# A change to a kernel

A Trainium2 kernel in raw Bass. Each change is traced through the code before it is run; then its result is given, and at the end why.

## The inputs

The reference program's inputs, by name, type and shape:

~~~text
x: float32 [32, 128, 128]
ctx_2048: float32 [32, 128, 256]
mask_BxS2_fk1: float32 [32, 128]
L0_xattn_W_src: float32 [256, 256]
L0_xattn_b_src: float32 [256]
L0_xattn_W_tgt: float32 [128, 128]
L0_xattn_b_tgt: float32 [128]
L0_xattn_W_out: float32 [128, 256]
L0_xattn_b_out: float32 [128]
L0_ffn_gate_w: float32 [8, 128]
L0_ffn_gate_b: float32 [8]
L0_ffn_w0: float32 [8, 256, 128]
L0_ffn_b0: float32 [8, 256]
L0_ffn_w1: float32 [8, 256, 128]
L0_ffn_b1: float32 [8, 256]
L0_ffn_w2: float32 [8, 128, 256]
L0_ffn_b2: float32 [8, 128]
~~~

## The kernel

This version passes the check below. Parts that the changes do not touch are left out, as marked.

~~~python
from contextlib import ExitStack
import concourse.bass as bass
from concourse import mybir
F32 = mybir.dt.float32
BF16 = mybir.dt.bfloat16
I32 = mybir.dt.int32
ALU = mybir.AluOpType
ACT = mybir.ActivationFunctionType
AX_X = mybir.AxisListType.X
P = 128
B, T, D, DS = 32, 128, 128, 256
HEADS, HD = 8, 16
HALF = HEADS // 2
# ... lines 14 to 37 stand in the diff
        engine.wait_ge(sem, count)
def live(b):
    return not isinstance(b, int) or 0 <= b < B
def stand(engine, waits_over):
# ... lines 42 to 48 stand in the diff
        def sem(name):
            return stack.enter_context(nc.semaphore(name))
        xres = sb("xres", [P, B, D])
        rows = sb("rows", [P, B, TOPK, RC])
        ctx = sb("ctx", [P, 4, 2, T])
        wat = sb("wat", [P, W_COLS])
        w01s = sb("w01s", [P, E * 2 * H])
        w2s = sb("w2s", [P, E * 2 * D])
        bias3 = sb("bias3", [P, BIASES], BF16)
# ... lines 58 to 63 stand in the diff
        keyb = sb("keyb", [P, B])
        gbias = sb("gbias", [P, E])
        con = sb("con", [P, C_COLS])
        idsb = sb("idsb", [P, B * TOPK], I32)
        ident_b = sb("ident_b", [P, P], BF16)
        tri_b = sb("tri_b", [P, P], BF16)
# ... lines 70 to 76 stand in the diff
        mv1 = sb("mv1", [P, 4, 2])
        ve1 = sb("ve1", [P, 4])
        rs1 = sb("rs1", [P, 4])
        st2 = sb("st2", [P, 2, 6])
        mv2 = sb("mv2", [P, 4, 2])
# ... lines 82 to 100 left out
        logits = sb("logits", [P, B, E])
        top = sb("top", [P, 2, GB])
        first = sb("first", [P, 2, GB])
        eqs = sb("eqs", [P, GB, E])
        hot = sb("hot", [P, 2, GB, E])
        lower = sb("lower", [P, GB, E])
# ... lines 107 to 113 stand in the diff
        rowinc = sb("rowinc", [P, E])
        counts = sb("counts", [P, 2 * E])
        place = sb("place", [P, E])
# ... lines 117 to 133 stand in the diff
        sorted_rows = nc.dram_tensor("sorted_rows", (TILES * P, RC), F32, kind="Internal").ap()
        expert_out = nc.dram_tensor("expert_out", (B * T * TOPK, D), F32, kind="Internal").ap()
        bank = [stack.enter_context(nc.psum_tensor(f"bank{i}", [P, 512], F32)) for i in range(8)]
        BK_XT, BK_KQ, BK_MAX, BK_SC, BK_PV, BK_TAIL = 0, 1, 2, 4, 6, 7
        ld_x = [sem(f"ld_x{i}") for i in range(4)]
        ld_w = sem("ld_w")
        ld_con = sem("ld_con")
        ld_small = sem("ld_small")
        ld_bias = sem("ld_bias")
        ld_mask = sem("ld_mask")
        ld_ew = sem("ld_ew")
        ld_ctx = [sem(f"ld_ctx{i}") for i in range(4)]
        blanked = sem("blanked")
        blank_ready = sem("blank_ready")
        bias_rows = sem("bias_rows")
        waits_over = sem("waits_over")
        su = sem("setup_vector")
        sg = sem("setup_gpsimd")
        pe_a, pe_b, pe_c, pe_d0, pe_d1, pe_e = (sem(f"pe_{k}") for k in (
            "xn_transposed", "kq", "v", "max0", "max1", "shift_transposed"))
        pe_f0, pe_f1, pe_g, pe_h, pe_i, pe_j, pe_k = (sem(f"pe_{k}") for k in (
            "scores0", "scores1", "weighted", "upd_transposed", "proj", "x2_transposed", "logits"))
        act_exp0, act_exp1, act_xnT, act_x2T, act_updT, act_v = (sem(f"act_{k}") for k in (
            "exp0", "exp1", "xnT", "x2T", "updT", "v"))
        dve_bn1, dve_agg1, dve_xn, dve_max, dve_mh, dve_mneg, dve_mT = (sem(f"dve_{k}") for k in (
            "bn1", "agg1", "xn", "max", "shift_high", "shift", "mT"))
        dve_k, dve_q, dve_rs, dve_upd, dve_x1, dve_bn2, dve_agg2, dve_x2n, dve_logit = (
            sem(f"dve_{k}") for k in ("k", "q", "rsum", "upd", "x1", "bn2", "agg2", "x2n", "logit"))
        pool_v1, pool_rs1, pool_v2, pool_rs2, pool_hm = (sem(f"pool_{k}") for k in (
            "var1", "rstd1", "var2", "rstd2", "headmask"))
        act_kq, act_rows = sem("act_kq_bf16"), sem("act_rows")
# ... lines 165 to 179 stand in the diff
                for u in range(U):
                    step(base + u, u)
        def run_attention(engine, step, after=None):
            for n in range(-4, U):
                step(n, n % U)
# ... lines 185 to 193 left out
        def _(sp):
            sp.dma_start(xres[:, 0:8, :], x[0:8].rearrange("b t d -> t b d")).then_inc(ld_x[0], 16)
            sp.dma_start(con[:], consts).then_inc(ld_con, 16)
            sp.dma_start(wat[:], w_attn).then_inc(ld_w, 16)
            def step(n, u):
                b = n + 4
                if live(b):
                    need(sp, pe_c, b - 3)
                    sp.dma_start(ctx[:, u], ctxT[bass.ds(b, 1)].rearrange("b p c s -> p (b c) s")).then_inc(
                        ld_ctx[u], 16)
            for n in range(-4, 0):
                step(n, n % U)
            for i in range(1, 4):
                sp.dma_start(xres[:, 8 * i:8 * i + 8, :],
# ... lines 208 to 213 stand in the diff
            def load_tile(i, r, q):
                need(sp, y_sent[r], 16 * q)
                sp.dma_start(xs[:, r, :], sorted_rows[bass.ds(i * P, P), :]).then_inc(ld_xs[r], 16)
            pairs = expert_out.rearrange("(b t k) d -> b t (k d)", b=B, k=TOPK)
            def load_pair(b, r):
# ... lines 219 to 245 stand in the diff
            act.dma_start(colsb[:], cols).then_inc(ld_small, 16)
            act.dma_start(gbias[:], gate_b.partition_broadcast(P)).then_inc(ld_small, 16)
            act.dma_start(idsb[:], ids).then_inc(ld_small, 16)
            act.dma_start(bias_f[:], biases).then_inc(ld_bias, 16)
            act.dma_start(maskr[:], mask_row.partition_broadcast(P)).then_inc(ld_mask, 16)
            act.wait_ge(su, 5)
            act.wait_ge(sg, 5)
            for k in range(3):
                act.dma_start(bias3[k:k + 1, :], bias_p[:, k, :]).then_inc(bias_rows, 16)
            act.wait_ge(blank_ready, 2)
            act.dma_start(sorted_rows.rearrange("(i p) c -> p i c", p=P),
                          blank[:].rearrange("p (i c) -> p i c", i=1).to_broadcast([P, TILES, RC])).then_inc(blanked, 16)
            act.wait_ge(su, 9)
            def step(n, u):
                if live(n):
                    p = u % 2
                    for half, (scored, done) in enumerate(((pe_f0, act_exp0), (pe_f1, act_exp1))):
                        need(act, scored, n + 1)
                        need(act, pe_g, n - 1)
                        stand(act, waits_over)
                        nc.scalar.activation(
                            attn[:, p, HALF * half:HALF * half + HALF, :],
                            bank[BK_SC + half][:].rearrange("p (h t) -> p h t", h=HALF), ACT.Exp,
                            bias=keyb[:, bass.ds(n, 1)], scale=HD ** -0.5).then_inc(done, 1)
# ... lines 270 to 273 left out
                if live(n - 2):
                    p = u % 2
                    need(act, dve_x2n, n - 1)
                    src = x2n[:, p, :].rearrange("p (o d) -> p o d", o=1).to_broadcast([P, TOPK, D])
                    nc.scalar.copy(rows[:, bass.ds(n - 2, 1), :, 0:D].rearrange("p b k d -> p (b k) d"),
                                   src).then_inc(act_rows, 1)
                if live(n - 1):
# ... lines 281 to 283 left out
                    nc.scalar.copy(updT[:, p, :], bank[BK_TAIL][:, 0:T]).then_inc(act_updT, 1)
                if live(n + 1):
# ... lines 286 to 288 left out
                    stand(act, waits_over)
                    nc.scalar.activation(vaug[:, p, :, 0:HD],
                                         bank[BK_PV][:, 0:D].rearrange("p (h d) -> p h d", h=HEADS),
                                         ACT.Identity, scale=colsb[:, bass.ds(n + 3, 1)]).then_inc(act_v, 1)
                if live(n + 2):
# ... lines 294 to 298 left out
                    nc.scalar.copy(q4b[:, p], q4[:, p]).then_inc(act_kq, 1)
            def transposed(n, u):
                if live(n + 2):
# ... lines 302 to 304 left out
                    nc.scalar.copy(xnT[:, r, :], bank[BK_XT][:, 0:T]).then_inc(act_xnT, 1)
                if live(n - 2):
                    p = u % 2
                    need(act, pe_j, n - 1)
                    need(act, pe_k, n - 3)
# ... lines 310 to 350 stand in the diff
        def _(pool):
            nc.gpsimd.memset(blank[:], 0.0).then_inc(blank_ready, 1)
            pool.wait_ge(blank_ready, 1)
            nc.gpsimd.memset(blank[:, D:D + 1].bitcast(I32), NOWHERE).then_inc(blank_ready, 1)
            nc.gpsimd.memset(bias3[:], 0.0).then_inc(sg, 1)
            nc.gpsimd.memset(mhalf[:], -0.5).then_inc(sg, 1)
            nc.gpsimd.memset(ones_b[:], 1.0).then_inc(sg, 1)
            nc.gpsimd.memset(mneg[:], 0.0).then_inc(sg, 1)
            nc.gpsimd.memset(vaug[:], 1.0).then_inc(sg, 1)
            nc.gpsimd.memset(onesf[:], 1.0).then_inc(sg, 1)
# ... lines 361 to 364 left out
            def rstd(done, v, agg, mv, ve, rs, c, r):
                need(pool, agg, c)
                stand(pool, waits_over)
                nc.gpsimd.tensor_scalar(ve[:, r:r + 1], mv[:, r, 1:2], EPS, None, ALU.add).then_inc(v, 1)
# ... lines 369 to 371 left out
            def step(n, u):
# ... lines 373 to 375 left out
                if live(n + 3):
                    need(pool, dve_q, n + 2)
                    stand(pool, waits_over)
                    mrow = maskr[:, bass.ds((n + 3) * T, T)].rearrange("p (o t) -> p o t", o=1)
                    nc.gpsimd.tensor_tensor(headmask[:, (u + 1) % 2], mrow.to_broadcast([P, HALF, T]), patt,
                                            ALU.mult).then_inc(pool_hm, 1)
# ... lines 382 to 411 stand in the diff
                nc.gpsimd.indirect_dma_start(
                    out=expert_out,
# ... lines 414 to 420 stand in the diff
            for i in range(TILES // R * R, TILES):
                send_y(i, i % R)
        @block.vector
        def _(dve):
            dve.wait_ge(ld_bias, 16)
            nc.vector.tensor_copy(bias_p[:, 0, :], bias_f[:]).then_inc(su, 1)
            dve.wait_ge(su, 1)
            nc.vector.tensor_tensor(bias_r[:, 0, :], bias_f[:], bias_p[:, 0, :], ALU.subtract).then_inc(su, 1)
# ... lines 429 to 431 left out
            nc.vector.tensor_tensor(bias_r[:, 1, :], bias_r[:, 0, :], bias_p[:, 1, :], ALU.subtract).then_inc(su, 1)
# ... lines 433 to 437 left out
            nc.vector.tensor_copy(row0_b[:], con[:, C_ROW0:C_ROW0 + 1].to_broadcast([P, P])).then_inc(su, 1)
# ... lines 439 to 441 left out
            nc.vector.tensor_scalar(maskb[:], maskr[:], 0.0, FAR, ALU.is_equal, ALU.mult).then_inc(su, 1)
            dve.wait_ge(ld_small, 48)
            nc.vector.tensor_scalar(keyb[:], colsb[:, 2:2 + B], 0.0, FAR, ALU.is_equal, ALU.mult).then_inc(su, 1)
# ... lines 445 to 448 left out
            def stats(b, v, bn, st):
                stand(dve, waits_over)
# ... lines 451 to 456 left out
            def step(n, u):
# ... lines 458 to 472 left out
                if live(n + 1):
                    for half, scored in enumerate((pe_d0, pe_d1)):
                        need(dve, scored, n + 2)
                        last = nc.vector.tensor_reduce(nmax[:, p1, HALF * half:HALF * half + HALF],
# ... lines 477 to 501 left out
                if live(n + 2):
# ... lines 503 to 505 left out
                    for half in range(2):
                        s = slice(64 * half, 64 * half + 64)
                        last = nc.vector.scalar_tensor_tensor(
                            kz[s, p2, half, :], bank[BK_KQ][s, 0:T], colsb[s, 0:1],
                            maskr[s, bass.ds((n + 2) * T, T)], ALU.add, ALU.mult)
                    last.then_inc(dve_k, 1)
                    need(dve, pool_hm, n + 3)
                    q = bank[BK_KQ][:, T:2 * T].rearrange("p (o t) -> p o t", o=1).to_broadcast([P, HALF, T])
                    nc.vector.scalar_tensor_tensor(q4[:, p2], q, colsb[:, 1:2], headmask[:, p2], ALU.add,
                                                   ALU.mult).then_inc(dve_q, 1)
                if live(n - 1):
# ... lines 517 to 519 left out
                    nc.vector.tensor_scalar(x2n[:, p1, :], batch(n - 1), mv2[:, s_1, 0:1], rs2[:, s_1:s_1 + 1],
                                            ALU.subtract, ALU.mult).then_inc(dve_x2n, 1)
                pv = bank[BK_PV][:, 0:HEADS * (HD + 1)].rearrange("p (h d) -> p h d", h=HEADS)
                if live(n):
                    need(dve, pe_g, n + 1)
                    nc.vector.reciprocal(rsum[:, p, :], pv[:, :, HD]).then_inc(dve_rs, 1)
                    need(dve, dve_rs, n + 1)
                    need(dve, pe_h, n - 1)
                    nc.vector.tensor_tensor(upd[:, p, :].rearrange("p (h d) -> p h d", h=HEADS), pv[:, :, 0:HD],
                                            rsum[:, p, :].rearrange("p (h o) -> p h o", o=1).to_broadcast(
                                                [P, HEADS, HD]), ALU.mult).then_inc(dve_upd, 1)
            steps = [0]
            def link(instruction):
                steps[0] += 1
                instruction.then_inc(route, 1)
# ... lines 535 to 561 stand in the diff
                nc.vector.tensor_copy(counts[:], src[:, 0:2 * E]).then_inc(counts_read, 1)
                dve.wait_ge(counts_read, g + 1)
                link(nc.vector.tensor_scalar(tiles_f[:], counts[:, E:2 * E], float(P - 1), None, ALU.add))
                link(nc.vector.tensor_copy(cnt_i[:], tiles_f[:]))
                link(nc.vector.tensor_scalar(cnt_i[:], cnt_i[:], P.bit_length() - 1, None, ALU.logical_shift_right))
                link(nc.vector.tensor_copy(tiles_f[:], cnt_i[:]))
                link(nc.vector.tensor_tensor_scan(tiles_inc[:], onesf[:, 0:E], tiles_f[:], 0.0, ALU.mult, ALU.add))
                link(nc.vector.tensor_tensor(place[:], tiles_inc[:], tiles_f[:], ALU.subtract))
                link(nc.vector.scalar_tensor_tensor(place[:], place[:], float(P), counts[:, 0:E], ALU.mult, ALU.add))
# ... lines 571 to 592 stand in the diff
                if n == ROUTE + 1:
                    choose(0, 1)
                    count(0)
                if n == ROUTE + 2:
# ... lines 597 to 606 left out
            loop_steps(dve, step, U, ROUTE)
            for n in range(ROUTE, ROUTE + U):
                step(n, n % U)
                after(n)
# ... lines 611 to 660 stand in the diff
            ident = con[:, C_IDENT:C_IDENT + P]
            pe.wait_ge(ld_con, 16)
            pe.wait_ge(ld_w, 16)
            pe.wait_ge(bias_rows, 48)
            pe.wait_ge(sg, 7)
            pe.wait_ge(su, 7)
            def mm(o, lhsT, rhs, start=True, stop=True):
                return nc.tensor.matmul(o, lhsT, rhs, start=start, stop=stop)
            def step(n, u):
# ... lines 670 to 673 left out
                if live(n + 2):
                    need(pe, dve_xn, n + 3)
                    need(pe, act_xnT, n + 2)
                    if isinstance(n, int) and n == ROUTE + 3:
                        pe.wait_ge(counts_read, 1)
                    nc.tensor.transpose(bank[BK_XT][:, 0:T], xn[:, u % 2, :], ident).then_inc(pe_a, 1)
                if live(n - 2):
                    need(pe, dve_x2n, n - 1)
                    need(pe, dve_mT, upto(n + 1))
                    nc.tensor.transpose(bank[BK_TAIL][:, 0:T], x2n[:, u % 2, :], ident).then_inc(pe_j, 1)
                if live(n):
                    scores(n, u, 1)
                if live(n - 2):
                    need(pe, act_x2T, n - 1)
                    mm(bank[BK_TAIL][:, 0:E], x2T[:, u % 2, :], wat[:, WG:WG + E]).then_inc(pe_k, 1)
                if live(n + 1):
# ... lines 690 to 692 left out
                    for half, done in enumerate((pe_d0, pe_d1)):
                        dst = bank[BK_MAX + half]
# ... lines 695 to 697 left out
                        for j in range(HALF):
                            last = mm(dst[:, j * T:j * T + T], q4b[:, p, j, :], kb[:, p, half, :], start=False,
# ... lines 700 to 705 left out
                if live(n + 1):
# ... lines 707 to 711 left out
                    dst = bank[BK_PV][:, 0:D]
# ... lines 713 to 715 left out
                if live(n - 1):
                    dst = bank[BK_TAIL][:, 0:D]
# ... lines 718 to 742 left out
            def weighted(n, p, half):
                need(pe, (act_exp0, act_exp1)[half], n + 1)
                for h in range(HALF * half, HALF * half + HALF):
                    last = mm(bank[BK_PV][:, h * (HD + 1):(h + 1) * (HD + 1)], attn[:, p, h, :], vaug[:, p, h, :])
                if half == 1:
                    last.then_inc(pe_g, 1)
            def scores(n, u, half):
                p = u % 2
                dst = bank[BK_SC + half]
# ... lines 752 to 755 left out
                for j in range(HALF):
                    last = mm(dst[:, j * T:j * T + T], sel_b[:, HALF * half + j, :], mT[:, p, :], start=False, stop=j == HALF - 1)
                last.then_inc((pe_f0, pe_f1)[half], 1)
            def count(g, dst):
                pe.wait_ge(counts_in, g + 1)
                mm(dst[:, 0:E], tri_b[:], rowsum_b[:])
                mm(dst[:, E:2 * E], ones_b[:], rowsum_b[:]).then_inc(counted, 1)
            def after(n):
                if n == ROUTE + 2:
# ... lines 765 to 817 stand in the diff
    import concourse.bacc as bacc
    from concourse.bass_utils import run_bass_kernel_spmd
    def get(name):
        return np.asarray(inputs[name])
    def c(a):
        return np.ascontiguousarray(a)
    x, context, mask = get("x"), get("ctx_2048"), get("mask_BxS2_fk1")
    w_src, w_tgt, w_out = get("L0_xattn_W_src"), get("L0_xattn_W_tgt"), get("L0_xattn_W_out")
    b_src = get("L0_xattn_b_src")
    ctxT = c(context.transpose(0, 2, 1).reshape(B, 2, P, T).transpose(0, 2, 1, 3))
    wkT, wvT = w_src[:D].T.reshape(2, P, D), w_src[D:].T.reshape(2, P, D)
    woT = w_out.T.reshape(2, P, D)
# ... lines 830 to 837 stand in the diff
    consts = np.zeros((P, C_COLS), np.float32)
    consts[:, C_IDENT:C_IDENT + P] = np.eye(P)
    consts[:, C_TRI:C_TRI + P] = p[:, None] < p[None, :]
    consts[:, C_PATT:C_PATT + HALF] = (p % 64 // HD)[:, None] == np.arange(HALF)[None, :]
    consts[:, C_SEL:C_SEL + HEADS] = (p // 64 * HALF + p % HALF)[:, None] == np.arange(HEADS)[None, :]
    consts[:, C_ROW0] = p == 0
    consts[:, C_REV:C_REV + E] = E - np.arange(E)[None, :]
    consts[:, C_TILE:C_TILE + GT] = np.arange(GT)[None, :]
# ... lines 846 to 852 stand in the diff
    handles = {k: nc.dram_tensor(k, v.shape, mybir.dt.from_np(v.dtype), kind="ExternalInput").ap()
               for k, v in arrays.items()}
    out = nc.dram_tensor("out", (B, T, D), F32, kind="ExternalOutput").ap()
    build(nc, *handles.values(), out)
    r = run_bass_kernel_spmd(nc, [arrays], core_ids=[0])
    return r.results[0]["out"]
~~~

## The check

Each version is built for the chip and then run in the instruction-level simulator with its race detector on. The run must end, and the outputs must be finite and agree with the reference within bounds. A version can fail by a data race, a semaphore race, a deadlock, NaN or inf, wrong values, a read of memory that it has not written, or a refusal by the build. The simulator fills memory that was never written with NaN and refuses most reads of bytes that still belong to an earlier tile. The race detector takes semaphore waits and drains, with what follows from them, as order. Queue order serves between TensorE's matmuls and transposes, except in the row-tile case below; on another engine it does not order a compute instruction's write after an earlier compute instruction's read, whatever the distance. It also counts as data races, when nothing orders them, two engines on one PSUM bank and 32-partition quadrant, reads included; two matmuls from different row tiles of one tiling mode into one bank and quadrant; and two Pool instructions in which different Q7 cores both read or both write the same 16 partitions, the cores being counted from each operand's start partition. A wait on an engine's compute instruction covers its earlier compute instructions. Most reads of SBUF or PSUM bytes last written under another tensor's name are refused, padding included.

## Change 1, to the kernel above

~~~diff
--- before.py
+++ after.py
@@ -14,24 +14,27 @@
 E, H, TOPK = 8, 256, 2
 EPS = 1e-5
 FAR = -1.0e30
-GROUPS = 2
-GB = B // GROUPS
-GT = GB * T * TOPK // P + E - 1
-TILES = GROUPS * GT
+GROUPS = ((0, 19), (19, 13))
+GB = max(size for _, size in GROUPS)
+GTILES = [size * T * TOPK // P + E - 1 for _, size in GROUPS]
+GT = max(GTILES)
+TILES = sum(GTILES)
 RC = D + 2
 NOWHERE = 1 << 20
 U = 4
 R = 8
-ROUTE = GB + U
+ROUTE = 20
 COMBINE = 7
-assert GB == 2 * R and GT < (COMBINE - 1) * R and COMBINE * R + GB < TILES
-assert ROUTE % U == 0 and B % U == 0
+TURNS_SENT = -(-(TOPK * GROUPS[1][1] + 5) // R)
+PREP = 4
+assert GTILES[0] < (COMBINE - 1) * R and COMBINE * R + GROUPS[0][1] < TILES and PREP < R
+assert ROUTE % U == 0 and B % U == 0 and ROUTE - 2 >= GROUPS[0][1] - 1
 WK, WV, WQ, WO, WG = 0, 2 * D, 4 * D, 5 * D, 7 * D
 W_COLS = 7 * D + E
 C_IDENT, C_TRI, C_PATT, C_SEL = 0, P, 2 * P, 2 * P + HALF
 C_ROW0, C_REV, C_TILE = C_SEL + HEADS, C_SEL + HEADS + 1, C_SEL + HEADS + 1 + E
 C_COLS = C_TILE + GT
-BV, BO, B01, B2 = 0, D, 2 * D, 2 * D + E * 2 * H
+BV, BO, B2 = 0, D, 2 * D
 BIASES = B2 + E * D
 def need(engine, sem, count):
     if not isinstance(count, int) or count > 0:
@@ -42,7 +45,7 @@
     engine.sem_inc(waits_over, 1)
 def upto(count):
     return min(count, B) if isinstance(count, int) else count
-def build(nc, x, ctxT, w_attn, cols, mask_row, gate_b, biases, w01, w2, consts, ids, out):
+def build(nc, x, ctxT, w_attn, cols, mask_row, gate_b, biases, b01, w01, w2, consts, ids, out):
     with ExitStack() as stack:
         def sb(name, shape, dt=F32):
             return stack.enter_context(nc.sbuf_tensor(name, shape, dt))
@@ -58,6 +61,7 @@
         bias_f = sb("bias_f", [P, BIASES // P])
         bias_r = sb("bias_r", [P, 2, BIASES // P])
         bias_p = sb("bias_p", [P, 3, BIASES // P], BF16)
+        b01s = sb("b01s", [P, E * 4])
         colsb = sb("colsb", [P, 2 + B])
         maskr = sb("maskr", [P, B * T])
         maskb = sb("maskb", [P, B * T], BF16)
@@ -70,7 +74,7 @@
         ones_b = sb("ones_b", [P, P], BF16)
         row0_b = sb("row0_b", [P, P], BF16)
         sel_b = sb("sel_b", [P, HEADS, P], BF16)
-        onesf = sb("onesf", [P, P])
+        onesf = sb("onesf", [P, E * GB])
         mhalf = sb("mhalf", [P, 1])
         blank = sb("blank", [P, RC])
         st1 = sb("st1", [P, 2, 6])
@@ -107,7 +111,7 @@
         gap = sb("gap", [P, GB])
         gexp = sb("gexp", [P, GB])
         gden = sb("gden", [P, GB])
-        picked = sb("picked", [P, E, GB])
+        picked = sb("picked", [P, E * GB])
         running = sb("running", [P, E * GB])
         rowsum = sb("rowsum", [P, E])
         rowsum_b = sb("rowsum_b", [P, E], BF16)
@@ -117,17 +121,17 @@
         cnt_i = sb("cnt_i", [P, E], I32)
         tiles_f = sb("tiles_f", [P, E])
         tiles_inc = sb("tiles_inc", [P, E])
-        posn = sb("posn", [P, E, GB])
+        posn = sb("posn", [P, E * GB])
         prod = sb("prod", [P, GB, E])
         dest_f = sb("dest_f", [P, 2, GB])
-        dest_i = sb("dest_i", [P, GROUPS, 2, GB], I32)
+        dest_i = sb("dest_i", [P, 2, B], I32)
         tcmp = sb("tcmp", [P, GT, E])
         texp = sb("texp", [P, GT])
         tile_expert = sb("tile_expert", [P, TILES], I32)
         xs = sb("xs", [P, R, RC])
         exT = sb("exT", [P, 2, P])
-        silu = sb("silu", [P, 2, H])
-        hid = sb("hid", [P, 2, H])
+        wbuf = sb("wbuf", [P, 2, 4, P])
+        silu = sb("silu", [P, 2, 2, P])
         hidT = sb("hidT", [P, 2, 2, P])
         ys = sb("ys", [P, R, D])
         yb = sb("yb", [P, R, TOPK, D])
@@ -165,15 +169,17 @@
         route = sem("route_step")
         gap_ready, gexp_ready = sem("gap_ready"), sem("gexp_ready")
         counts_in, counted, counts_read, routed = (sem(k) for k in ("counts_in", "counted", "counts_read", "routed"))
-        sent = [sem(f"rows_sent{g}") for g in range(GROUPS)]
+        sent = [sem(f"rows_sent{g}") for g in range(len(GROUPS))]
         ld_xs = [sem(f"ld_tile{i}") for i in range(R)]
         y_sent = [sem(f"y_sent{i}") for i in range(R)]
-        pe_T, pe_H, pe_A, pe_Y = (sem(f"pe_{k}") for k in ("tile_transposed", "hidden", "hid_transposed", "y"))
-        act_exT, act_silu = sem("act_exT"), sem("act_silu")
-        dve_hid, dve_hidT, dve_y = sem("dve_hid"), sem("dve_hidT"), sem("dve_y")
+        pe_T, pe_H1, pe_H0, pe_Y = (sem(f"pe_{k}") for k in ("tile_transposed", "hidden1", "hidden0", "y"))
+        act_exT, act_silu, act_w = sem("act_exT"), sem("act_silu"), sem("act_w")
+        dve_hid, dve_w, dve_y = sem("dve_hid"), sem("dve_w"), sem("dve_y")
         ld_yb = [sem(f"ld_yb{i}") for i in range(R)]
         dve_y0, dve_out, st_out = sem("dve_y0"), sem("dve_out"), sem("st_out")
         block = stack.enter_context(nc.Block())
+        def expert(engine, i):
+            return engine.value_load(tile_expert[0:1, bass.ds(i, 1)], min_val=0, max_val=E - 1)
         def loop_steps(engine, step, lo, hi):
             with engine.Fori(lo // U, hi // U) as q:
                 base = engine.snap(q * U)
@@ -208,6 +214,7 @@
                              x[8 * i:8 * i + 8].rearrange("b t d -> t b d")).then_inc(ld_x[i], 16)
             for n in range(0, 4):
                 step(n, n % U)
+            sp.dma_start(b01s[:], b01).then_inc(ld_ew, 16)
             sp.dma_start(w01s[:], w01).then_inc(ld_ew, 16)
             sp.dma_start(w2s[:], w2).then_inc(ld_ew, 16)
             loop_steps(sp, step, 4, B - 4)
@@ -219,27 +226,33 @@
                 need(sp, dve_out, b - (R - 1))
                 sp.dma_start(yb[:, r].rearrange("p k d -> p (k d)"),
                              pairs[bass.ds(b, 1)].rearrange("b t c -> (b t) c")).then_inc(ld_yb[r], 16)
-            sp.wait_ge(sent[0], 16 * TOPK * GB)
+            def load_tiles(lo, hi, combining=False):
+                i = lo
+                while i < hi:
+                    if i % R or i + R > hi or combining:
+                        load_tile(i, i % R, i // R)
+                        b = i - COMBINE * R
+                        if combining and b < GROUPS[0][1]:
+                            load_pair(b, b % R)
+                        i += 1
+                    else:
+                        with sp.Fori(i // R, hi // R) as q:
+                            for r in range(R):
+                                load_tile(q * R + r, r, q)
+                        i = hi // R * R
+            sp.wait_ge(sent[0], 16 * TOPK * GROUPS[0][1])
             sp.wait_ge(blanked, 16)
             for i in range(R):
                 load_tile(i, i, 0)
-            with sp.Fori(1, GT // R) as q:
-                for r in range(R):
-                    load_tile(q * R + r, r, q)
-            sp.wait_ge(sent[1], 16 * TOPK * GB)
-            with sp.Fori(GT // R, COMBINE) as q:
-                for r in range(R):
-                    load_tile(q * R + r, r, q)
+            load_tiles(R, GTILES[0])
+            sp.wait_ge(sent[1], 16 * TOPK * GROUPS[1][1])
+            load_tiles(GTILES[0], COMBINE * R)
             for r in range(R):
-                sp.wait_ge(y_sent[r], 16 * len(range(r, GT, R)))
-            for i in range(COMBINE * R, COMBINE * R + GB):
-                load_tile(i, i % R, i // R)
-                load_pair(i - COMBINE * R, i % R)
-            for i in range(COMBINE * R + GB, TILES):
-                load_tile(i, i % R, i // R)
+                sp.wait_ge(y_sent[r], 16 * len(range(r, GTILES[0], R)))
+            load_tiles(COMBINE * R, TILES, combining=True)
             for r in range(R):
                 sp.wait_ge(y_sent[r], 16 * len(range(r, TILES, R)))
-            for b in range(GB, B):
+            for b in range(GROUPS[1][0], B):
                 load_pair(b, b % R)
         @block.scalar
         def _(act):
@@ -310,41 +323,62 @@
                     nc.scalar.copy(x2T[:, p, :], bank[BK_TAIL][:, 0:T]).then_inc(act_x2T, 1)
             def weigh(g):
                 act.wait_ge(gap_ready, g + 1)
-                nc.scalar.activation(gexp[:], gap[:], ACT.Exp).then_inc(gexp_ready, 1)
+                size = GROUPS[g][1]
+                nc.scalar.activation(gexp[:, 0:size], gap[:, 0:size], ACT.Exp).then_inc(gexp_ready, 1)
             def after(n):
                 if n == ROUTE + 2:
                     weigh(0)
             run_attention(act, step, after)
             def tile_T(i, p):
                 need(act, pe_T, i + 1)
-                need(act, pe_H, i - 1)
-                nc.scalar.copy(exT[:, p, :], bank[BK_XT][:, 0:P]).then_inc(act_exT, 1)
+                need(act, pe_H0, i - 1)
+                nc.scalar.copy(exT[:, p, :], bank[(BK_XT, BK_TAIL)[p]][:, 0:P]).then_inc(act_exT, 1)
+            def tile_w(i, p):
+                need(act, pe_H0, i - 1)
+                stand(act, waits_over)
+                e = expert(act, i)
+                nc.scalar.copy(wbuf[:, p, 2:4, :].rearrange("p c h -> p (c h)"),
+                               w01s[:, bass.ds(e * (2 * H) + H, H)]).then_inc(act_w, 1)
             def tile_silu(i, p):
-                need(act, pe_H, i + 1)
+                need(act, pe_H1, i + 1)
                 need(act, dve_hid, i - 1)
-                nc.scalar.activation(silu[:, p, :], bank[BK_MAX + p][:, H:2 * H], ACT.Silu).then_inc(act_silu, 1)
+                stand(act, waits_over)
+                e = expert(act, i)
+                for c in range(2):
+                    last = nc.scalar.activation(silu[:, p, c, :], bank[BK_MAX + p][:, c * P:c * P + P], ACT.Silu,
+                                                bias=b01s[:, bass.ds(e * 4 + (2 + c), 1)])
+                last.then_inc(act_silu, 1)
+            def tile_step(i, p):
+                tile_silu(i, p)
+                if not isinstance(i, int) or i + 2 < TILES:
+                    tile_T(i + 2, p)
+                    tile_w(i + 2, p)
             def store(b):
                 act.wait_ge(dve_out, b + 1)
                 act.dma_start(out[b], xres[:, b, :]).then_inc(st_out, 16)
-            tile_T(0, 0)
-            tile_T(1, 1)
-            weigh(1)
+            act.wait_ge(routed, 1)
+            act.wait_ge(ld_ew, 48)
             for i in range(2):
-                tile_silu(i, i)
-                tile_T(i + 2, i)
-            with act.Fori(1, COMBINE * R // 2) as q:
-                base = act.snap(q * 2)
-                for p in range(2):
-                    tile_silu(base + p, p)
-                    tile_T(base + (p + 2), p)
+                tile_T(i, i)
+                tile_w(i, i)
+            for i in range(R):
+                tile_step(i, i % 2)
+                if i == PREP - 1:
+                    weigh(1)
+            def tile_turns(lo, hi):
+                with act.Fori(lo * R // 2, hi * R // 2) as q:
+                    base = act.snap(q * 2)
+                    for p in range(2):
+                        tile_step(base + p, p)
+            tile_turns(1, GTILES[0] // R - 1)
+            act.wait_ge(routed, 2)
+            tile_turns(GTILES[0] // R - 1, COMBINE)
             for i in range(COMBINE * R, TILES):
-                tile_silu(i, i % 2)
-                if i + 2 < TILES:
-                    tile_T(i + 2, i % 2)
+                tile_step(i, i % 2)
                 b = i - COMBINE * R - 2
-                if 0 <= b < GB:
+                if 0 <= b < GROUPS[0][1]:
                     store(b)
-            for b in range(GB, B):
+            for b in range(TILES - COMBINE * R - 2, B):
                 store(b)
             act.wait_ge(st_out, 16 * B)
         @block.gpsimd
@@ -382,30 +416,26 @@
                 if live(n - 1):
                     need(pool, dve_x2n, n - 4)
                     rstd(pool_rs2, pool_v2, dve_agg2, mv2, ve2, rs2, n, (u - 1) % 4)
-            def send(g, b):
-                for k in range(TOPK):
-                    nc.gpsimd.indirect_dma_start(
-                        out=sorted_rows,
-                        out_offset=bass.IndirectOffsetOnAxis(ap=dest_i[:, g, k, b - g * GB:b - g * GB + 1], axis=0),
-                        in_=rows[:, b, k, :], in_offset=None,
-                        bounds_check=TILES * P - 1, oob_is_err=False).then_inc(sent[g], 16)
+            def send(g, b, k):
+                nc.gpsimd.indirect_dma_start(
+                    out=sorted_rows,
+                    out_offset=bass.IndirectOffsetOnAxis(ap=dest_i[:, k, b:b + 1], axis=0),
+                    in_=rows[:, b, k, :], in_offset=None,
+                    bounds_check=TILES * P - 1, oob_is_err=False).then_inc(sent[g], 16)
             for n in range(-4, U):
                 step(n, n % U)
             loop_steps(pool, step, U, ROUTE + U)
-            waiting = list(range(GB))
+            waiting = [(b, k) for b in range(GROUPS[0][1]) for k in range(TOPK)]
+            per_step = -(-len(waiting) // (B + 3 - ROUTE - U))
             for n in range(ROUTE + U, B + 3):
                 step(n, n % U)
                 if n == ROUTE + U:
                     pool.wait_ge(blanked, 16)
                     pool.wait_ge(routed, 1)
-                    pool.wait_ge(act_rows, GB)
-                for b in waiting[:2]:
-                    send(0, b)
-                waiting = waiting[2:]
-            pool.wait_ge(routed, 2)
-            pool.wait_ge(act_rows, B)
-            for b in range(GB, B):
-                send(1, b)
+                    pool.wait_ge(act_rows, GROUPS[0][1])
+                for b, k in waiting[:per_step]:
+                    send(0, b, k)
+                waiting = waiting[per_step:]
             def send_y(i, r):
                 need(pool, dve_y, i + 1)
                 stand(pool, waits_over)
@@ -414,7 +444,21 @@
                     out_offset=bass.IndirectOffsetOnAxis(ap=xs[:, r, D:D + 1].bitcast(I32), axis=0),
                     in_=ys[:, r, :], in_offset=None,
                     bounds_check=B * T * TOPK - 1, oob_is_err=False).then_inc(y_sent[r], 16)
-            with pool.Fori(0, TILES // R) as q:
+            def send_some(i):
+                pair = i - PREP - 1
+                if pair < TOPK * GROUPS[1][1]:
+                    send(1, GROUPS[1][0] + pair // TOPK, pair % TOPK)
+            for i in range(R):
+                if i == PREP + 1:
+                    pool.wait_ge(act_rows, B)
+                    pool.wait_ge(routed, 2)
+                send_y(i, i)
+                if i > PREP:
+                    send_some(i)
+            for i in range(R, TURNS_SENT * R):
+                send_y(i, i % R)
+                send_some(i)
+            with pool.Fori(TURNS_SENT, TILES // R) as q:
                 base = pool.snap(q * R)
                 for r in range(R):
                     send_y(base + r, r)
@@ -535,27 +579,38 @@
                 dve.wait_ge(route, steps[0])
             def wide(ap, shape, where):
                 return ap.rearrange(where, o=1).to_broadcast(shape)
-            rev = con[:, C_REV:C_REV + E].rearrange("p (o e) -> p o e", o=1).to_broadcast([P, GB, E])
-            pk = picked[:].rearrange("p e b -> p (e b)")
+            def of_group(g):
+                lo, size = GROUPS[g]
+                return slice(lo, lo + size), size
             def choose(g, k):
-                src = lower[:] if k else logits[:, GB * g:GB * g + GB, :]
+                members, size = of_group(g)
+                shape = [P, size, E]
+                rev = con[:, C_REV:C_REV + E].rearrange("p (o e) -> p o e", o=1).to_broadcast(shape)
+                src = lower[:, 0:size] if k else logits[:, members, :]
                 if k == 0:
-                    dve.wait_ge(dve_logit, GB * (g + 1))
-                link(nc.vector.tensor_reduce(top[:, k, :], src, AX_X, ALU.max))
-                link(nc.vector.tensor_tensor(eqs[:], src, wide(top[:, k, :], [P, GB, E], "p (b o) -> p b o"),
+                    dve.wait_ge(dve_logit, members.stop)
+                eq, best, which = eqs[:, 0:size], top[:, k, 0:size], first[:, k, 0:size]
+                link(nc.vector.tensor_reduce(best, src, AX_X, ALU.max))
+                link(nc.vector.tensor_tensor(eq, src, wide(best, shape, "p (b o) -> p b o"), ALU.is_equal))
+                link(nc.vector.tensor_tensor(eq, eq, rev, ALU.mult))
+                link(nc.vector.tensor_reduce(which, eq, AX_X, ALU.max))
+                link(nc.vector.tensor_tensor(hot[:, k, 0:size], wide(which, shape, "p (b o) -> p b o"), rev,
                                              ALU.is_equal))
-                link(nc.vector.tensor_tensor(eqs[:], eqs[:], rev, ALU.mult))
-                link(nc.vector.tensor_reduce(first[:, k, :], eqs[:], AX_X, ALU.max))
-                link(nc.vector.tensor_tensor(hot[:, k], wide(first[:, k, :], [P, GB, E], "p (b o) -> p b o"),
-                                             rev, ALU.is_equal))
                 if k == 0:
-                    link(nc.vector.scalar_tensor_tensor(lower[:], hot[:, 0], -3.0e38, src, ALU.mult, ALU.add))
+                    link(nc.vector.scalar_tensor_tensor(lower[:, 0:size], hot[:, 0, 0:size], -3.0e38, src, ALU.mult,
+                                                        ALU.add))
             def count(g):
-                nc.vector.tensor_tensor(gap[:], top[:, 1, :], top[:, 0, :], ALU.subtract).then_inc(gap_ready, 1)
-                link(nc.vector.tensor_tensor(picked[:].rearrange("p e b -> p b e"), hot[:, 0], hot[:, 1], ALU.add))
-                link(nc.vector.tensor_reduce(rowsum[:], picked[:], AX_X, ALU.add))
+                size = of_group(g)[1]
+                nc.vector.tensor_tensor(gap[:, 0:size], top[:, 1, 0:size], top[:, 0, 0:size], ALU.subtract).then_inc(
+                    gap_ready, 1)
+                pk = picked[:, 0:E * size]
+                by_expert = pk.rearrange("p (e b) -> p e b", e=E)
+                link(nc.vector.tensor_tensor(pk.rearrange("p (e b) -> p b e", e=E), hot[:, 0, 0:size],
+                                             hot[:, 1, 0:size], ALU.add))
+                link(nc.vector.tensor_reduce(rowsum[:], by_expert, AX_X, ALU.add))
                 nc.vector.tensor_copy(rowsum_b[:], rowsum[:]).then_inc(counts_in, 1)
-                link(nc.vector.tensor_tensor_scan(running[:], onesf[:, 0:E * GB], pk, 0.0, ALU.mult, ALU.add))
+                link(nc.vector.tensor_tensor_scan(running[:, 0:E * size], onesf[:, 0:E * size], pk, 0.0, ALU.mult,
+                                                  ALU.add))
                 link(nc.vector.tensor_tensor_scan(rowinc[:], onesf[:, 0:E], rowsum[:], 0.0, ALU.mult, ALU.add))
             def read_counts(g, src):
                 dve.wait_ge(counted, g + 1)
@@ -571,22 +626,33 @@
                 link(nc.vector.tensor_tensor(place[:], place[:], rowinc[:], ALU.subtract))
                 link(nc.vector.tensor_tensor(place[:], place[:], rowsum[:], ALU.add))
             def route_rows(g):
-                link(nc.vector.tensor_tensor(posn[:].rearrange("p e b -> p (e b)"), running[:], pk, ALU.subtract))
-                link(nc.vector.tensor_tensor(posn[:], posn[:], wide(place[:], [P, E, GB], "p (e o) -> p e o"), ALU.add))
+                members, size = of_group(g)
+                first_tile = sum(GTILES[:g])
+                pos = posn[:, 0:E * size]
+                by_expert = pos.rearrange("p (e b) -> p e b", e=E)
+                link(nc.vector.tensor_tensor(pos, running[:, 0:E * size], picked[:, 0:E * size], ALU.subtract))
+                link(nc.vector.tensor_tensor(by_expert, by_expert, wide(place[:], [P, E, size], "p (e o) -> p e o"),
+                                             ALU.add))
                 for k in range(TOPK):
-                    link(nc.vector.tensor_tensor(prod[:], hot[:, k], posn[:].rearrange("p e b -> p b e"), ALU.mult))
-                    link(nc.vector.tensor_reduce(dest_f[:, k, :], prod[:], AX_X, ALU.add))
-                link(nc.vector.tensor_scalar(dest_i[:, g], dest_f[:], float(g * GT * P), None, ALU.add))
+                    link(nc.vector.tensor_tensor(prod[:, 0:size], hot[:, k, 0:size],
+                                                 pos.rearrange("p (e b) -> p b e", e=E), ALU.mult))
+                    link(nc.vector.tensor_reduce(dest_f[:, k, 0:size], prod[:, 0:size], AX_X, ALU.add))
+                link(nc.vector.tensor_scalar(dest_i[:, :, members], dest_f[:, :, 0:size], float(first_tile * P), None,
+                                             ALU.add))
+                tiles = GTILES[g]
+                shape = [P, tiles, E]
                 link(nc.vector.tensor_tensor(
-                    tcmp[:], tiles_inc[:].rearrange("p (o e) -> p o e", o=1).to_broadcast([P, GT, E]),
-                    wide(con[:, C_TILE:C_TILE + GT], [P, GT, E], "p (i o) -> p i o"), ALU.is_le))
-                link(nc.vector.tensor_reduce(texp[:], tcmp[:], AX_X, ALU.add))
-                link(nc.vector.tensor_scalar(tile_expert[:, GT * g:GT * g + GT], texp[:], float(E - 1), None, ALU.min))
+                    tcmp[:, 0:tiles], tiles_inc[:].rearrange("p (o e) -> p o e", o=1).to_broadcast(shape),
+                    wide(con[:, C_TILE:C_TILE + tiles], shape, "p (i o) -> p i o"), ALU.is_le))
+                link(nc.vector.tensor_reduce(texp[:, 0:tiles], tcmp[:, 0:tiles], AX_X, ALU.add))
+                link(nc.vector.tensor_scalar(tile_expert[:, first_tile:first_tile + tiles], texp[:, 0:tiles],
+                                             float(E - 1), None, ALU.min))
                 dve.wait_ge(gexp_ready, g + 1)
-                link(nc.vector.tensor_scalar(gden[:], gexp[:], 1.0, None, ALU.add))
-                weight = rows[:, GB * g:GB * g + GB, :, D + 1]
-                link(nc.vector.reciprocal(weight[:, :, 0], gden[:]))
-                nc.vector.tensor_tensor(weight[:, :, 1], gexp[:], weight[:, :, 0], ALU.mult).then_inc(routed, 1)
+                link(nc.vector.tensor_scalar(gden[:, 0:size], gexp[:, 0:size], 1.0, None, ALU.add))
+                weight = rows[:, members, :, D + 1]
+                link(nc.vector.reciprocal(weight[:, :, 0], gden[:, 0:size]))
+                nc.vector.tensor_tensor(weight[:, :, 1], gexp[:, 0:size], weight[:, :, 0], ALU.mult).then_inc(
+                    routed, 1)
             def after(n):
                 if n == ROUTE:
                     choose(0, 0)
@@ -611,50 +677,62 @@
             loop_steps(dve, step, ROUTE + U, B - U)
             for n in range(B - U, B + 3):
                 step(n, n % U)
-            for k in range(TOPK):
-                choose(1, k)
-            count(1)
-            def tile_hidT(i, p):
-                need(dve, pe_A, i + 1)
+            def tile_w(i, p):
+                need(dve, pe_H0, i - 1)
+                e = expert(dve, i)
+                nc.vector.tensor_copy(wbuf[:, p, 0:2, :].rearrange("p c h -> p (c h)"),
+                                      w01s[:, bass.ds(e * (2 * H), H)]).then_inc(dve_w, 1)
+            def tile_hid(i, p):
+                need(dve, act_silu, i + 1)
+                need(dve, pe_H0, i + 1)
                 need(dve, pe_Y, i - 1)
-                nc.vector.tensor_copy(hidT[:, p], bank[BK_KQ][:, 0:2 * P].rearrange("p (c t) -> p c t", c=2)).then_inc(
-                    dve_hidT, 1)
+                stand(dve, waits_over)
+                e = expert(dve, i)
+                for c in range(2):
+                    last = nc.vector.scalar_tensor_tensor(
+                        hidT[:, p, c, :], bank[BK_SC + p][:, c * P:c * P + P], b01s[:, bass.ds(e * 4 + c, 1)],
+                        silu[:, p, c, :], ALU.add, ALU.mult)
+                last.then_inc(dve_hid, 1)
             def tile_y(i, r, q):
                 need(dve, pe_Y, i + 1)
                 need(dve, y_sent[r], 16 * q)
-                nc.vector.tensor_scalar(ys[:, r, :], bank[BK_PV][:, 0:D], xs[:, r, D + 1:D + 2], None,
+                nc.vector.tensor_scalar(ys[:, r, :], bank[(BK_KQ, BK_PV)[r % 2]][:, 0:D], xs[:, r, D + 1:D + 2], None,
                                         ALU.mult).then_inc(dve_y, 1)
-            def tile_hid(i, p):
-                need(dve, act_silu, i + 1)
-                need(dve, pe_A, i - 1)
-                nc.vector.tensor_tensor(hid[:, p, :], bank[BK_MAX + p][:, 0:H], silu[:, p, :], ALU.mult).then_inc(
-                    dve_hid, 1)
             def tile_step(i, r, q, qy):
-                if not isinstance(i, int) or i >= 2:
-                    tile_hidT(i - 2, r % 2)
-                    tile_y(i - 2, (r - 2) % R, qy)
-                if not isinstance(i, int) or i < TILES:
+                static = isinstance(i, int)
+                if not static or i < TILES:
                     tile_hid(i, r % 2)
+                if not static or i >= 1:
+                    tile_y(i - 1, (r - 1) % R, qy)
+                if not static or i + 2 < TILES:
+                    tile_w(i + 2, r % 2)
             def combine(b, r, q):
                 dve.wait_ge(ld_yb[r], 16 * (q + 1))
                 nc.vector.tensor_tensor(batch(b), batch(b), yb[:, r, 0, :], ALU.add).then_inc(dve_y0, 1)
                 dve.wait_ge(dve_y0, b + 1)
                 nc.vector.tensor_tensor(batch(b), batch(b), yb[:, r, 1, :], ALU.add).then_inc(dve_out, 1)
+            dve.wait_ge(ld_ew, 48)
+            for i in range(2):
+                tile_w(i, i)
             for i in range(R):
                 tile_step(i, i, 0, 0)
-                if i == 1:
+                if i < TOPK:
+                    choose(1, i)
+                if i == PREP - 2:
+                    count(1)
+                if i == PREP - 1:
                     read_counts(1, bank[BK_TAIL])
-                if i == 2:
+                if i == PREP:
                     route_rows(1)
             with dve.Fori(1, COMBINE) as q:
                 for r in range(R):
-                    tile_step(q * R + r, r, q, q - 1 if r < 2 else q)
-            for i in range(COMBINE * R, TILES + 2):
-                tile_step(i, i % R, i // R, (i - 2) // R)
+                    tile_step(q * R + r, r, q, q - 1 if r < 1 else q)
+            for i in range(COMBINE * R, TILES + 1):
+                tile_step(i, i % R, i // R, (i - 1) // R)
                 b = i - COMBINE * R - 2
-                if 0 <= b < GB:
+                if 0 <= b < GROUPS[0][1]:
                     combine(b, b % R, b // R)
-            for b in range(GB, B):
+            for b in range(TILES + 1 - COMBINE * R - 2, B):
                 combine(b, b % R, b // R)
         @block.tensor
         def _(pe):
@@ -765,53 +843,59 @@
                     pe.wait_ge(act_xnT, n + 3)
                     count(0, bank[BK_XT])
             run_attention(pe, step, after)
-            def expert(i):
-                return pe.value_load(tile_expert[0:1, bass.ds(i, 1)], min_val=0, max_val=E - 1)
             def tile_T(i, r, q):
                 need(pe, ld_xs[r], (q + 1) * 16)
-                need(pe, act_exT, i)
-                nc.tensor.transpose(bank[BK_XT][:, 0:P], xs[:, r, 0:D], ident).then_inc(pe_T, 1)
-            def tile_H(i, p, e):
+                need(pe, act_exT, i - 1)
+                nc.tensor.transpose(bank[(BK_XT, BK_TAIL)[r % 2]][:, 0:P], xs[:, r, 0:D], ident).then_inc(pe_T, 1)
+            def tile_H(i, p):
                 need(pe, act_exT, i + 1)
+                need(pe, act_w, i + 1)
+                need(pe, act_silu, i - 1)
+                for c in range(2):
+                    last = mm(bank[BK_MAX + p][:, c * P:c * P + P], wbuf[:, p, 2 + c, :], exT[:, p, :])
+                last.then_inc(pe_H1, 1)
+                need(pe, dve_w, i + 1)
                 need(pe, dve_hid, i - 1)
-                dst = bank[BK_MAX + p][:]
-                mm(dst, exT[:, p, :], w01s[:, bass.ds(e * (2 * H), 2 * H)], stop=False)
-                mm(dst, ones_b[:], bias3[:, bass.ds(e * (2 * H) + B01, 2 * H)], start=False).then_inc(pe_H, 1)
-            def tile_A(i, p):
+                for c in range(2):
+                    last = mm(bank[BK_SC + p][:, c * P:c * P + P], wbuf[:, p, c, :], exT[:, p, :])
+                last.then_inc(pe_H0, 1)
+            def tile_Y(i, p):
                 need(pe, dve_hid, i + 1)
-                need(pe, dve_hidT, i)
-                for c in range(2):
-                    last = nc.tensor.transpose(bank[BK_KQ][:, c * P:c * P + P], hid[:, p, c * P:c * P + P], ident)
-                last.then_inc(pe_A, 1)
-            def tile_Y(i, p, e):
-                need(pe, dve_hidT, i + 1)
-                need(pe, dve_y, i)
-                dst = bank[BK_PV][:, 0:D]
+                need(pe, dve_y, i - 1)
+                e = expert(pe, i)
+                dst = bank[(BK_KQ, BK_PV)[p]][:, 0:D]
                 for c in range(2):
                     mm(dst, hidT[:, p, c, :], w2s[:, bass.ds(e * (2 * D) + c * D, D)], start=c == 0, stop=False)
                 mm(dst, ones_b[:], bias3[:, bass.ds(e * D + B2, D)], start=False).then_inc(pe_Y, 1)
-            def tile_step(i, r, q, ahead=True):
+            def tile_step(i, r, q):
                 static = isinstance(i, int)
-                if not static or i >= 2:
-                    tile_A(i - 2, r % 2)
                 if not static or i < TILES:
-                    tile_H(i, r % 2, expert(i))
-                if not static or i >= 2:
-                    tile_Y(i - 2, r % 2, expert(i - 2))
+                    tile_H(i, r % 2)
+                if not static or i >= 1:
+                    tile_Y(i - 1, (r - 1) % 2)
                 if not static or i + 2 < TILES:
+                    if static and i == PREP - 1:
+                        pe.wait_ge(counts_read, 2)
                     tile_T(i + 2, (r + 2) % R, q if r < R - 2 else q + 1)
-            pe.wait_ge(ld_ew, 32)
+            pe.wait_ge(ld_ew, 48)
+            pe.wait_ge(routed, 1)
+            pe.wait_ge(dve_logit, B)
+            pe.wait_ge(dve_upd, B)
             tile_T(0, 0, 0)
             tile_T(1, 1, 0)
             for i in range(R):
                 tile_step(i, i, 0)
-                if i == 0:
+                if i == PREP - 2:
+                    pe.wait_ge(act_exT, i + 2)
                     count(1, bank[BK_TAIL])
+            def tile_turns(lo, hi):
+                with pe.Fori(lo, hi) as q:
+                    for r in range(R):
+                        tile_step(q * R + r, r, q)
+            tile_turns(1, GTILES[0] // R)
             pe.wait_ge(routed, 2)
-            with pe.Fori(1, TILES // R) as q:
-                for r in range(R):
-                    tile_step(q * R + r, r, q)
-            for i in range(TILES // R * R, TILES + 2):
+            tile_turns(GTILES[0] // R, TILES // R)
+            for i in range(TILES // R * R, TILES + 1):
                 tile_step(i, i % R, i // R)
 def kernel(**inputs):
     import numpy as np
@@ -830,8 +914,8 @@
     w_attn = c(np.concatenate([wkT[0], wkT[1], wvT[0], wvT[1], w_tgt.T, woT[0], woT[1], get("L0_ffn_gate_w").T], 1))
     cols = c(np.concatenate([b_src[:D, None], get("L0_xattn_b_tgt")[:, None], mask.T], 1))
     biases = c(np.concatenate([b_src[D:], get("L0_xattn_b_out"),
-                               np.concatenate([get("L0_ffn_b0"), get("L0_ffn_b1")], 1).reshape(-1),
                                get("L0_ffn_b2").reshape(-1)]).reshape(P, BIASES // P))
+    b01 = c(np.stack([get("L0_ffn_b0"), get("L0_ffn_b1")], 1).reshape(E, 2, 2, P).transpose(3, 0, 1, 2).reshape(P, E * 4))
     w01 = c(np.concatenate([get("L0_ffn_w0"), get("L0_ffn_w1")], 1).transpose(2, 0, 1).reshape(P, E * 2 * H))
     w2 = c(get("L0_ffn_w2").reshape(E, D, 2, P).transpose(3, 0, 2, 1).reshape(P, E * 2 * D))
     p = np.arange(P)
@@ -846,7 +930,7 @@
     token = (np.arange(B)[None, :, None] * T + p[:, None, None]) * TOPK + np.arange(TOPK)[None, None, :]
     arrays = {
         "x": c(x), "ctxT": ctxT, "w_attn": w_attn, "cols": cols, "mask_row": c(mask.reshape(1, -1)[0]),
-        "gate_b": c(get("L0_ffn_gate_b")), "biases": biases, "w01": w01, "w2": w2, "consts": consts,
+        "gate_b": c(get("L0_ffn_gate_b")), "biases": biases, "b01": b01, "w01": w01, "w2": w2, "consts": consts,
         "ids": c(token.reshape(P, B * TOPK).astype(np.int32)),
     }
     nc = bacc.Bacc("TRN2", target_bir_lowering=False, num_devices=1)
~~~

### Trace

**Step 1. Hunks in order.**
- Constants: `GROUPS = ((0, 19), (19, 13))`, GB = 19, GTILES = [38+7, 26+7] = [45, 33], GT = 45, TILES = 78, ROUTE = 20, TURNS_SENT = ceil(31/8) = 4, PREP = 4. BIASES falls from 5376 to 1280.
- `build` takes `b01`. New `b01s`; `onesf`, `picked` and `posn` reshaped; `dest_i` becomes [P, 2, B]. `wbuf` is added, `silu` reshaped, `hid` dropped.
- Semaphores: pe_H1, pe_H0, act_w and dve_w come in; pe_H, pe_A and dve_hidT go. New helper `expert`.
- SP: a third `ld_ew` DMA; `load_tiles` handles unequal groups.
- ACT: `weigh` by size, `tile_w`, biased Silu, new store ranges.
- Pool: `send(g, b, k)`; group 1 sends are interleaved with `send_y`.
- DVE: routing by size, `tile_w`, `tile_hid` writes hidT, new combine ranges.
- PE: hidden computed transposed, banks XT/TAIL for T, MAX+p and SC+p for H, KQ/PV for Y.
- Host: `biases` shortened, `b01` built.

**Step 2. Constants and space.** The asserts give 45 < 48, 56+19 = 75 < 78, 4 < 8 and 18 >= 18, so all hold. `wbuf` adds 4096 bytes per partition, while `bias3` loses 4096 bf16 elements, which is 8192 bytes. The reshaped routing tensors add about 1 KiB and `hid` leaves with 2 KiB. The total shrinks.

**Step 3. Host layouts.** `biases` holds 128+128+1024 = 1280 = 128 x 10 elements. `b01` has column e*4 + 2*j + c, with j = 0 for b0 and j = 1 for b1. ACT reads `e * 4 + (2 + c)` with w1 in `wbuf[:, p, 2:4]`; DVE reads `e * 4 + c` with w0. The largest index is 31 of 32. The product `wbuf.T @ exT` is [hidden, token], which is the layout that `hidT` needs as stationary operand. The values agree.

**Step 4. Group 0 routing.** Does `dve.wait_ge(dve_logit, members.stop)`, 19 at n = 20, wait on a logit that DVE has yet to write? The DVE logit lines are left out. PE puts logits of n-2 into BK_TAIL in step n and then the projection of n-1 into the same bank, which DVE needs in step n for x2n of n-1. The logit read of batch 18 therefore belongs to step 20, in line with the assert `ROUTE - 2 >= GROUPS[0][1] - 1`. Pool sends 38 pairs at ceil(38/11) = 4 per step, which fits.

**Step 5. From attention to tiles.** PE waits `routed` 1, `dve_logit` B and `dve_upd` B. Those cover the DVE reads of TAIL, MAX, KQ and PV. The ACT exps of SC were awaited by `weighted`. T(0) in XT and T(1) in TAIL start clean. All three users wait `ld_ew` 48 for three DMAs.

**Step 6. Group 1 routing between tiles 0 and 5.** Can the engines block each other? DVE runs `count(1)` after step 2. PE runs `count(1, TAIL)` after step 2, behind `act_exT` 4, so tile 3 has left TAIL. PE step 3 performs H(3) and Y(2), then waits `counts_read` 2 before T(5). DVE step 3 needs only H(3), silu(3) and Y(2), after which it reads the counts. ACT step 3 gets T(5) and then `weigh(1)`. DVE `route_rows(1)` after step 4 gets `gexp_ready` 2. Pool waits `routed` 2 only at tile 5. The chain is acyclic.

**Step 7. Steady tile step, i = 20.** `exT` and `wbuf` of parity p are rewritten at `pe_H0 >= i - 1`; `silu` at `dve_hid >= i - 1`; `hidT` at `pe_Y >= i - 1`; bank MAX+p at `act_silu >= i - 1`; bank SC+p at `dve_hid >= i - 1`; KQ/PV at `dve_y >= i - 1`; XT/TAIL at `act_exT >= i - 1`. Each names tile i-2 as complete. ACT reads banks 2, 3, 0 and 7 and DVE reads 4, 5, 1 and 6, so they never share a bank. The Trainium skill's PSUM page says a `first_mm` clears only bits, not data, so the second column block leaves the first intact.

**Step 8. Loads and sends.** `load_tiles(8, 45)` takes 8 to 39 in the loop and 40 to 44 singly; `load_tiles(45, 56)` takes 45 to 47, then 48 to 55. Group 1 pairs 0 to 25 go out at tiles 5 to 30, before the `sent[1]` wait for 416 matters. SP loads pairs 0 to 18 at tiles 56 to 74 and `range(19, 32)` afterwards. All 32 pairs are loaded.

**Step 9. Do the combine ranges also cover 32 batches?** On DVE, i runs over `range(56, 79)` and `b = i - COMBINE * R - 2` goes from -2 to 20. The test `0 <= b < GROUPS[0][1]` admits 0 to 18 only. The tail is `for b in range(TILES + 1 - COMBINE * R - 2, B)`, that is 79-58 = 21 to 31. Batches 19 and 20 are in neither part.

The semaphores follow. After combine(18), `dve_y0` is 19 and `dve_out` is 19. Combine(21) waits `ld_yb[5]` for 48. SP's load_pair(21) needs `dve_out` 14, so that arrives. The first add raises `dve_y0` to 20. Then `dve.wait_ge(dve_y0, b + 1)` asks for 22. Only `combine` increments that semaphore and only on DVE, which is now stopped. It never passes.

**Step 10. The ACT stores.** Here i runs 56 to 77. Batches 0 to 18 are stored at i = 58 to 76, and b = 19 at i = 77 is refused. The tail `range(TILES - COMBINE * R - 2, B)` starts at 20. `store(20)` waits `dve_out` 21 against 19, and stands too. Even with DVE running, `st_out` would reach 31*16 = 496, short of `16 * B` = 512.

**Step 11. Something earlier?** `dest_i[:, :, 19:32]` is disjoint from the columns 0 to 18 that Pool may be reading. `tile_expert[45:78]` is written while the readers stay below 45; ACT and PE wait `routed` 2 before going past. `gexp` is rewritten only after ACT's `routed` 1. No earlier fault appears in the printed lines.

**Step 12. Weighing.** The skipped batches 19 and 20 stop DVE at combine(21) on every schedule, because `dve_y0` can reach only 20 against 22. ACT then waits for `dve_out` 21. Wrong values would need the run to end, which it cannot. The forecast is a hang near the end of the kernel.

Verdict before the run: it deadlocks (chance of passing: 3 in 100).

### Result

The version deadlocked.

~~~text
DeadlockException: Deadlock detected!
simulate(): machine quiescent with 17 timeline(s) still parked — deadlock:
  core 0 I-2866: parked on SemWait { wait: SyncWait { sync_type: semaphore, id: 206, ant_name: Some("dve_out"), wait_mode: sem_ge_imm, wait_value: Some(21), wait_reg: None }, receive_overhead_ns: 4 }
  core 0 I-366: parked on SemWait { wait: SyncWait { sync_type: semaphore, id: 206, ant_name: Some("dve_out"), wait_mode: sem_ge_imm, wait_value: Some(20), wait_reg: None }, receive_overhead_ns: 0 }
  core 0 I-6849: parked on SemWait { wait: SyncWait { sync_type: semaphore, id: 205, ant_name: Some("dve_y0"), wait_mode: sem_ge_imm, wait_value: Some(22), wait_reg: None }, receive_overhead_ns: 7 }
[cut]
~~~

## Trying a fix

Steps 9 and 10 found it: `dve_y0` 22 is combine(21) on DVE, `dve_out` 21 is store(20) on ACT, and `dve_out` 20 is load_pair(27) on SP. The message is cut. Both tails must start where the in-loop bound ends, at `GROUPS[1][0]`, as SP's does.

~~~diff
--- before.py
+++ after.py
@@ -379,5 +379,5 @@
                 if 0 <= b < GROUPS[0][1]:
                     store(b)
-            for b in range(TILES - COMBINE * R - 2, B):
+            for b in range(GROUPS[1][0], B):
                 store(b)
             act.wait_ge(st_out, 16 * B)
@@ -733,5 +733,5 @@
                 if 0 <= b < GROUPS[0][1]:
                     combine(b, b % R, b // R)
-            for b in range(TILES + 1 - COMBINE * R - 2, B):
+            for b in range(GROUPS[1][0], B):
                 combine(b, b % R, b // R)
         @block.tensor
~~~

Batches 0 to 18 stay in the loops and 19 to 31 follow, so `dve_y0` and `dve_out` climb by one to 32 and `st_out` reaches 512. Combine(19) comes after the last tile_y, so SP's wait on all `y_sent` cannot block it. No buffer or semaphore is added. The remaining risk is a race or wrong value that the hang hid in the new tile pipeline or its left-out lines. Chance of passing: 85 in 100.

The patched version passed the check.

The run confirms the cause: with both tails at 19 the hang is gone and no second fault shows; the patched version was not run on a chip. The patch cures the fault and gives up nothing of the change. The two edits were run only together. Another place to mend is `COMBINE * R + GROUPS[0][1] < TILES`: it would accept 76 tiles, where ACT's guarded loop ends at batch 17 and its patched tail would skip 18.

## Why change 1 failed

The rule comes from the code: a wait on a count indexed by batch, such as `dve.wait_ge(dve_y0, b + 1)`, assumes that every earlier batch was combined. A tail must therefore start at the first batch that the loop did not take, which is here the first that its guard refuses. Before the change, the guard and both tails used the same bound, `GB`, so no batch could fall between them as long as the loop ran far enough to reach the guard's last batch.

A chip would hang too: the Trainium skill's page on debugging hangs names unsatisfiable semaphore waits as a usual cause.

The trace in hindsight. The forecast was right, by the right cause. Steps 9 and 10 decided it and hold; the patched version closes both gaps.

Step 8 is false in "All 32 pairs are loaded": in the failing version load_pair(27) needs `dve_out` 20 and the count stays at 19, so pairs 0 to 26 can load and SP stands, a parked wait that the trace did not foresee. The ranges it gives do cover 32.

Step 4 rested on left-out DVE logit lines. The passing run, which keeps that routing, settles this doubt and those of steps 5 to 7 for the simulator.

To carry over. When a loop over a fixed group is re-bounded, list the indices that the loop reaches and its guard admits, and check that the tail loop starts at the very next one, on each engine. Then compare each wait indexed by batch with the number of increments made.
